# A change to a kernel

A Trainium2 kernel in Tile for eight cores. Each change is traced through the code before it is run; then its result is given, and at the end why.

## The inputs

From the reference program:

~~~python
kernel_name = 'mk_adaln_ffn_d1_seqx_r4_8b305b'
~~~

The reference program's inputs, by name, type and shape, before any split over the cores:

~~~text
x: bfloat16 [128, 64, 1024]
cond_128: bfloat16 [128, 128]
L0_cond_W0: bfloat16 [128, 128]
L0_cond_b0: bfloat16 [128]
L0_cond_W1: bfloat16 [128, 128]
L0_cond_b1: bfloat16 [128]
L0_cond_W2: bfloat16 [128, 8]
L0_cond_b2: bfloat16 [8]
L0_cond_weight: bfloat16 [8, 64, 64, 1]
L0_cond_bias_k: bfloat16 [8, 64]
L0_ffn_base_W: bfloat16 [1024, 1024]
L0_ffn_router_W: bfloat16 [8, 1024]
L0_ffn_lora_A: bfloat16 [8, 1024, 16]
L0_ffn_lora_B: bfloat16 [8, 16, 1024]
~~~

## The kernel

This version passes the check below.

~~~python
from concourse import bass, mybir
from concourse.libnrt import PhysicalAddress, get_dma_mask_from_physical, logical_to_physical_core_id
ET = mybir.EngineType
AF = mybir.ActivationFunctionType
ALU = mybir.AluOpType
AX = mybir.AxisListType
BF = mybir.dt.bfloat16
F32 = mybir.dt.float32
U32 = mybir.dt.uint32
NT = 8
KC = 8
HALF = 512
def input_shard_spec():
    mesh = ("core_a", "core_b", "hbm")
    return {"x": (mesh, None, None), "cond_128": (mesh, None)}
def kernel(tc, ins, outs):
    nc = tc.nc
    out_rows = outs[0].rearrange("b i d -> (b i) d")
    x_rows = ins["x"].rearrange("b i d -> (b i) d")
    with (
        tc.sbuf_pool(name="const", bufs=1) as cp,
        tc.sbuf_pool(name="big", bufs=4) as bp,
        tc.sbuf_pool(name="work", bufs=2) as wp,
        tc.psum_pool(name="ps_y", bufs=2) as ps_y,
        tc.psum_pool(name="ps_o", bufs=2) as ps_o,
        tc.psum_pool(name="ps_s", bufs=1) as ps_s,
    ):
        recv = [[cp.tile([128, 7, HALF], BF, name=f"recv{t}_{h}") for h in range(2)] for t in range(NT)]
        xt = [cp.tile([128, 1024], BF, name=f"xt{t}") for t in range(NT)]
        wn = [bp.tile([128, 2, 1024], BF, name=f"wn{c}", tag="big") for c in range(4)]
        wt = [cp.tile([128, KC, HALF], BF, name=f"wt{h}") for h in range(2)]
        cond = cp.tile([16, 128], BF, name="cond")
        w0 = cp.tile([128, 128], BF, name="w0")
        w1 = cp.tile([128, 128], BF, name="w1")
        w2 = cp.tile([128, 8], BF, name="w2")
        b0 = cp.tile([128, 1], BF, name="b0")
        b1 = cp.tile([128, 1], BF, name="b1")
        b2 = cp.tile([16, 8], BF, name="b2")
        w8 = cp.tile([8, 64, 2, 64], BF, name="w8")
        biask = cp.tile([8, 64], BF, name="biask")
        rt = cp.tile([8, 1024], BF, name="rt")
        la = cp.tile([128, 8, KC, 16], BF, name="la")
        lb = cp.tile([128, 1024], BF, name="lb")
        ar = cp.tile([128, KC, 136], BF, name="ar")
        ident = cp.tile([128, 128], BF, name="ident")
        iota8 = cp.tile([128, 8], F32, name="iota8")
        bd = cp.tile([128, NT, 2, 64], BF, name="bd")
        bias_bc = cp.tile([128, NT, 128], F32, name="bias_bc")
        warm = cp.tile([128, 1], F32, name="warm")
        with tc.manual_schedule():
            nc.scalar.dma_start(out=cond[:], in_=ins["cond_128"][:, :])
            nc.scalar.dma_start(out=w0[:], in_=ins["L0_cond_W0"][:, :])
            nc.sync.dma_start(out=b0[:], in_=ins["L0_cond_b0"].rearrange("(p o) -> p o", o=1))
            nc.sync.dma_start(out=w1[:], in_=ins["L0_cond_W1"][:, :])
            nc.sync.dma_start(out=b1[:], in_=ins["L0_cond_b1"].rearrange("(p o) -> p o", o=1))
            wsrc = ins["L0_ffn_base_W"].rearrange("(c p) d -> p c d", p=128)
            nc.sync.dma_start(out=wn[0][:], in_=wsrc[:, 0:2, :])
            nc.scalar.dma_start(out=w2[:], in_=ins["L0_cond_W2"][:, :])
            ksrc = ins["L0_cond_weight"].rearrange("k o i u -> k o (i u)")
            nc.sync.dma_start(out=w8[:, :, 0, :], in_=ksrc)
            nc.sync.dma_start(out=w8[:, :, 1, :], in_=ksrc)
            nc.sync.dma_start(out=wn[1][:], in_=wsrc[:, 2:4, :])
            nc.sync.dma_start(out=xt[0][:], in_=x_rows[0:128, :])
            nc.gpsimd.memset(ident[:], 0.0)
            nc.gpsimd.affine_select(out=ident[:], in_=ident[:], compare_op=ALU.not_equal, fill=1.0,
                                    base=0, pattern=[[-1, 128]], channel_multiplier=1)
            nc.gpsimd.dma_start(out=b2[:], in_=ins["L0_cond_b2"].rearrange("(u k) -> u k", u=1).to_broadcast([16, 8]))
            nc.gpsimd.dma_start(out=biask[:], in_=ins["L0_cond_bias_k"][:, :])
            nc.gpsimd.dma_start(out=rt[:], in_=ins["L0_ffn_router_W"][:, :])
            nc.gpsimd.dma_start(out=la[:], in_=ins["L0_ffn_lora_A"].rearrange("e (p k) r -> p e k r", k=KC))
            nc.gpsimd.dma_start(out=lb[:], in_=ins["L0_ffn_lora_B"].rearrange("e r d -> (e r) d"))
            nc.gpsimd.iota(iota8[:], pattern=[[1, 8]], base=0, channel_multiplier=0,
                           allow_small_or_imprecise_dtypes=True)
            nc.gpsimd.memset(bd[:], 0.0)
            nc.vector.memset(warm[:], 0.0)
            nc.scalar.activation(warm[:], warm[:], AF.Gelu)
            nc.sync.dma_start(out=wn[2][:], in_=wsrc[:, 4:6, :])
            nc.sync.dma_start(out=wn[3][:], in_=wsrc[:, 6:8, :])
            for t in range(1, NT):
                nc.sync.dma_start(out=xt[t][:], in_=x_rows[t * 128:(t + 1) * 128, :])
            pc = ps_s.tile([128, 16], BF, name="pc", tag="t")
            nc.tensor.transpose(pc[:], cond[:], ident[0:16, 0:16])
            condT = cp.tile([128, 16], BF, name="condT")
            nc.vector.tensor_copy(condT[:], pc[:])
            p1 = ps_s.tile([128, 16], F32, name="p1", tag="a")
            nc.tensor.matmul(p1[:], w0[:], condT[:], start=True, stop=True)
            h1 = cp.tile([128, 16], BF, name="h1")
            nc.scalar.activation(h1[:], p1[:], AF.Gelu, bias=b0[:])
            p2 = ps_s.tile([128, 16], F32, name="p2", tag="t")
            nc.tensor.matmul(p2[:], w1[:], h1[:], start=True, stop=True)
            h2 = cp.tile([128, 16], BF, name="h2")
            nc.scalar.activation(h2[:], p2[:], AF.Gelu, bias=b1[:])
            p3 = ps_s.tile([16, 8], F32, name="p3", tag="a")
            nc.tensor.matmul(p3[:], h2[:], w2[:], start=True, stop=True)
            lg = cp.tile([16, 8], F32, name="lg")
            nc.vector.tensor_tensor(lg[:], p3[:], b2[:], ALU.add)
            mx = cp.tile([16, 1], F32, name="mx")
            nc.vector.tensor_reduce(mx[:], lg[:], axis=AX.X, op=ALU.max)
            z = cp.tile([16, 8], F32, name="z")
            nc.vector.tensor_scalar(z[:], lg[:], mx[:], None, ALU.subtract)
            th = cp.tile([16, 8], F32, name="th")
            nc.scalar.activation(th[:], z[:], AF.Tanh, scale=0.5)
            den = cp.tile([16, 8], F32, name="den")
            nc.vector.tensor_scalar(den[:], th[:], -1.0, 1.0, ALU.mult, ALU.add)
            nc.vector.reciprocal(den[:], den[:])
            ex = cp.tile([16, 8], F32, name="ex")
            sm = cp.tile([16, 1], F32, name="sm")
            nc.vector.scalar_tensor_tensor(ex[:], th[:], 1.0, den[:], ALU.add, ALU.mult)
            nc.vector.tensor_reduce(sm[:], ex[:], axis=AX.X, op=ALU.add)
            nc.vector.reciprocal(sm[:], sm[:])
            att = cp.tile([16, 8], BF, name="att")
            nc.vector.tensor_scalar(att[:], ex[:], sm[:], None, ALU.mult)
            p4 = ps_s.tile([8, 16], BF, name="p4", tag="t")
            nc.tensor.transpose(p4[:], att[:], ident[0:16, 0:16])
            attT = cp.tile([8, 16], BF, name="attT")
            nc.vector.tensor_copy(attT[:], p4[:])
            def w_half(h):
                for c in range(4 * h, 4 * h + 4):
                    pw = ps_o.tile([128, KC, 128], BF, name="pw", tag=f"o{c % 2}")
                    src = wn[c // 2][:, c % 2, :].rearrange("p (q k) -> p k q", k=KC)
                    for k in range(KC):
                        nc.tensor.transpose(pw[:, k, :], src[:, k, :], ident[:])
                    dst = wt[h][:, :, (c % 4) * 128:(c % 4 + 1) * 128]
                    if c % 2:
                        nc.vector.tensor_copy(dst, pw[:])
                    else:
                        nc.scalar.copy(dst, pw[:])
            pg = [ps_y.tile([128, 32, 16], F32, name="pg", tag="y") for _ in range(2)]
            for o in range(64):
                nc.tensor.matmul(pg[o // 32][:, o % 32, :], w8[:, o, :, :].rearrange("k u i -> k (u i)"),
                                 attT[:], start=True, stop=True)
            for s in range(2):
                eng = nc.vector.tensor_copy if s else nc.scalar.copy
                for q in range(2):
                    eng(bd[64 * s:64 * s + 64, :, s, 32 * q:32 * q + 32],
                        pg[q][64 * s:64 * s + 64, :, :].rearrange("p o (j s) -> p s j o", s=2)[:, s])
            pb = [ps_y.tile([128, 8, 64], F32, name="pb", tag="y") for _ in range(2)]
            for b in range(16):
                nc.tensor.matmul(pb[b // 8][:, b % 8, :], attT[:, b:b + 1].to_broadcast([8, 128]), biask[:],
                                 start=True, stop=True)
            for q in range(2):
                nc.scalar.copy(bias_bc[:, 4 * q:4 * q + 4, :], pb[q][:].rearrange("p (j s) o -> p j (s o)", s=2))
            pr = ps_s.tile([128, KC, 8], BF, name="pr", tag="t")
            rsrc = rt[:].rearrange("e (q k) -> e k q", k=KC)
            for k in range(KC):
                nc.tensor.transpose(pr[:, k, :], rsrc[:, k, :], ident[0:8, 0:8])
            nc.vector.tensor_copy(ar[:, :, 128:136], pr[:])
            nc.gpsimd.tensor_copy(ar[:, :, 0:128].rearrange("p k (e r) -> p k e r", e=8),
                                  la[:].rearrange("p e k r -> p k e r"))
            yts = {}
            def mix(t):
                yt = [wp.tile([128, 4, 128], BF, name=f"yt{q}", tag=f"yt{q}") for q in range(2)]
                src = xt[t][:].rearrange("p (q k) -> p k q", k=KC)
                for q in range(2):
                    py = ps_y.tile([128, 4, 128], F32, name="py", tag="y")
                    for k in range(4):
                        nc.tensor.matmul(py[:, k, :], src[:, 4 * q + k, :], bd[:, t].rearrange("p s o -> p (s o)"),
                                         start=True, stop=True)
                    nc.vector.tensor_tensor(yt[q][:], py[:], bias_bc[:, t:t + 1, :].to_broadcast([128, 4, 128]), ALU.add)
                yts[t] = yt
            def yk(t, k):
                return yts[t][k // 4][:, k % 4, :]
            w_half(0)
            mix(0)
            ob = []
            for t in range(NT):
                if t % 2 == 0:
                    pair = bp.tile([128, 2, 2, HALF], BF, name=f"ob{t}", tag="big")
                ob.append([pair[:, t % 2, h, :] for h in range(2)])
                pa = ps_s.tile([128, 136], F32, name="pa", tag="a")
                for k in range(KC):
                    nc.tensor.matmul(pa[:], yk(t, k), ar[:, k, :], start=k == 0, stop=k == KC - 1)
                mx8 = wp.tile([128, 8], F32, name="mx8")
                nc.vector.max(mx8[:], pa[:, 128:136])
                ix8 = wp.tile([128, 8], U32, name="ix8")
                nc.vector.max_index(ix8[:], mx8[:], pa[:, 128:136])
                df = wp.tile([128, 1], F32, name="df")
                nc.vector.tensor_tensor(df[:], mx8[:, 0:1], mx8[:, 1:2], ALU.subtract)
                tn = wp.tile([128, 1], F32, name="tn")
                nc.scalar.activation(tn[:], df[:], AF.Tanh, scale=0.5)
                ixf = wp.tile([128, 2], F32, name="ixf")
                nc.vector.tensor_copy(ixf[:], ix8[:, 0:2])
                rw = wp.tile([128, 2], F32, name="rw")
                nc.vector.tensor_scalar(rw[:, 0:1], tn[:], 1.0, None, ALU.add)
                nc.vector.tensor_scalar(rw[:, 1:2], tn[:], -1.0, 1.0, ALU.mult, ALU.add)
                oh = wp.tile([128, 8], F32, name="oh")
                nc.vector.tensor_scalar(oh[:], iota8[:], ixf[:, 0:1], rw[:, 0:1], ALU.is_equal, ALU.mult)
                wd = wp.tile([128, 8], F32, name="wd")
                nc.vector.tensor_scalar(wd[:], iota8[:], ixf[:, 1:2], rw[:, 1:2], ALU.is_equal, ALU.mult)
                nc.vector.tensor_tensor(wd[:], wd[:], oh[:], ALU.add)
                ms = wp.tile([128, 8, 16], BF, name="ms")
                nc.vector.tensor_tensor(ms[:], pa[:, 0:128].rearrange("p (e r) -> p e r", e=8),
                                        wd[:].rearrange("p (e u) -> p e u", u=1).to_broadcast([128, 8, 16]), ALU.mult)
                po = [ps_o.tile([128, HALF], F32, name="po", tag=f"o{h}") for h in range(2)]
                def base(h):
                    for k in range(KC):
                        nc.tensor.matmul(po[h][:], yk(t, k), wt[h][:, k, :], start=k == 0, stop=False)
                base(0)
                pm = ps_s.tile([128, 128], BF, name="pm", tag="t")
                nc.tensor.transpose(pm[:], ms[:].rearrange("p e r -> p (e r)"), ident[:])
                mt = wp.tile([128, 128], BF, name="mt")
                nc.scalar.copy(mt[:], pm[:])
                if t == 0:
                    w_half(1)
                if t + 1 < NT:
                    mix(t + 1)
                def finish(h):
                    nc.tensor.matmul(po[h][:], mt[:], lb[:, h * HALF:(h + 1) * HALF], start=False, stop=True)
                    nc.vector.tensor_tensor(ob[t][h], po[h][:], xt[t][:, h * HALF:(h + 1) * HALF], ALU.add)
                finish(0)
                base(1)
                finish(1)
            flat = [recv[t][h][:] for t in range(NT) for h in range(2)]
            with tc.collective(replica_groups=[list(range(8))], shared_outs=flat, sems=2 * NT) as cc:
                for arm in tc.SwitchCoreId(engines=[ET.Pool, ET.SP], n=128):
                    rank = arm.logical % 8
                    def phys(r):
                        return logical_to_physical_core_id(arm.logical - rank + r, arm.node_id_4)
                    if rank:
                        pa0 = PhysicalAddress.from_phys(phys(0), node_id=arm.node_id_4)
                        mask = get_dma_mask_from_physical(int(arm) % 128, phys(0))
                        for t in range(NT):
                            for h in range(2):
                                cc.remote_dma(recv[t][h][:, rank - 1, :], ob[t][h], remote_sem=cc.sems[2 * t + h],
                                              pid=pa0.pnc, routing_id=pa0.rid, dma_engine_mask=mask)
                    else:
                        cc.wait_entry_barrier(synchronizes=flat)
                        incs = sum(get_dma_mask_from_physical(phys(r), phys(0)).bit_count() for r in range(1, 8))
                        for t in range(NT):
                            for h in range(2):
                                cols = slice(h * HALF, (h + 1) * HALF)
                                nc.sync.dma_start(out=out_rows[t * 128:(t + 1) * 128, cols], in_=ob[t][h])
                                cc.wait_inc(cc.sems[2 * t + h], incs, acquire=[recv[t][h][:]])
                                dst = out_rows.rearrange("(r t p) d -> t p r d", r=8, t=NT)[t, :, 1:8, cols]
                                nc.sync.dma_start(out=dst, in_=recv[t][h][:])
~~~

## The check

Each version is built for the chip and then run in the instruction-level simulator with its race detector on. The run must end, and the outputs must be finite and agree with the reference within bounds. A version can fail by a data race, a semaphore race, a deadlock, NaN or inf, wrong values, a read of memory that it has not written, or a refusal by the build. The simulator fills memory that was never written with NaN and refuses most reads of bytes that still belong to an earlier tile. Tile gives a tile its slot at its first write; tiles of one tag take their slots in the order in which the code first writes them, while other ready work may be reordered; a deadlock over slots is found when the kernel is built.

## Change 1, to the kernel above

~~~diff
--- before.py
+++ after.py
@@ -33,51 +33,70 @@
         w0 = cp.tile([128, 128], BF, name="w0")
         w1 = cp.tile([128, 128], BF, name="w1")
         w2 = cp.tile([128, 8], BF, name="w2")
+        w2h = cp.tile([128, 8], BF, name="w2h")
         b0 = cp.tile([128, 1], BF, name="b0")
         b1 = cp.tile([128, 1], BF, name="b1")
-        b2 = cp.tile([16, 8], BF, name="b2")
-        w8 = cp.tile([8, 64, 2, 64], BF, name="w8")
-        biask = cp.tile([8, 64], BF, name="biask")
+        b2 = cp.tile([1, 8], BF, name="b2")
+        b2h = cp.tile([1, 8], BF, name="b2h")
+        w8 = cp.tile([128, 4, 64], BF, name="w8")
+        biask = cp.tile([128, 4], BF, name="biask")
         rt = cp.tile([8, 1024], BF, name="rt")
         la = cp.tile([128, 8, KC, 16], BF, name="la")
         lb = cp.tile([128, 1024], BF, name="lb")
         ar = cp.tile([128, KC, 136], BF, name="ar")
         ident = cp.tile([128, 128], BF, name="ident")
+        ones = cp.tile([1, 16], BF, name="ones")
+        mask = cp.tile([128, 16], F32, name="mask")
         iota8 = cp.tile([128, 8], F32, name="iota8")
         bd = cp.tile([128, NT, 2, 64], BF, name="bd")
         bias_bc = cp.tile([128, NT, 128], F32, name="bias_bc")
         warm = cp.tile([128, 1], F32, name="warm")
-        with tc.manual_schedule():
-            nc.scalar.dma_start(out=cond[:], in_=ins["cond_128"][:, :])
+        flat = [recv[t][h][:] for t in range(NT) for h in range(2)]
+        with (
+            tc.manual_schedule(),
+            tc.collective(replica_groups=[list(range(8))], shared_outs=flat, sems=2 * NT) as cc,
+        ):
+            wsrc = ins["L0_ffn_base_W"].rearrange("(c p) d -> p c d", p=128)
+            nc.sync.dma_start(out=cond[:], in_=ins["cond_128"][:, :])
             nc.scalar.dma_start(out=w0[:], in_=ins["L0_cond_W0"][:, :])
-            nc.sync.dma_start(out=b0[:], in_=ins["L0_cond_b0"].rearrange("(p o) -> p o", o=1))
             nc.sync.dma_start(out=w1[:], in_=ins["L0_cond_W1"][:, :])
-            nc.sync.dma_start(out=b1[:], in_=ins["L0_cond_b1"].rearrange("(p o) -> p o", o=1))
-            wsrc = ins["L0_ffn_base_W"].rearrange("(c p) d -> p c d", p=128)
             nc.sync.dma_start(out=wn[0][:], in_=wsrc[:, 0:2, :])
-            nc.scalar.dma_start(out=w2[:], in_=ins["L0_cond_W2"][:, :])
-            ksrc = ins["L0_cond_weight"].rearrange("k o i u -> k o (i u)")
-            nc.sync.dma_start(out=w8[:, :, 0, :], in_=ksrc)
-            nc.sync.dma_start(out=w8[:, :, 1, :], in_=ksrc)
             nc.sync.dma_start(out=wn[1][:], in_=wsrc[:, 2:4, :])
             nc.sync.dma_start(out=xt[0][:], in_=x_rows[0:128, :])
+            nc.sync.dma_start(out=wn[2][:], in_=wsrc[:, 4:6, :])
+            nc.sync.dma_start(out=wn[3][:], in_=wsrc[:, 6:8, :])
+            for t in range(1, NT):
+                nc.sync.dma_start(out=xt[t][:], in_=x_rows[t * 128:(t + 1) * 128, :])
             nc.gpsimd.memset(ident[:], 0.0)
             nc.gpsimd.affine_select(out=ident[:], in_=ident[:], compare_op=ALU.not_equal, fill=1.0,
                                     base=0, pattern=[[-1, 128]], channel_multiplier=1)
-            nc.gpsimd.dma_start(out=b2[:], in_=ins["L0_cond_b2"].rearrange("(u k) -> u k", u=1).to_broadcast([16, 8]))
-            nc.gpsimd.dma_start(out=biask[:], in_=ins["L0_cond_bias_k"][:, :])
+            nc.gpsimd.dma_start(out=b0[:], in_=ins["L0_cond_b0"].rearrange("(p o) -> p o", o=1))
+            nc.gpsimd.dma_start(out=w2[:], in_=ins["L0_cond_W2"][:, :])
+            nc.gpsimd.dma_start(out=b1[:], in_=ins["L0_cond_b1"].rearrange("(p o) -> p o", o=1))
+            nc.gpsimd.dma_start(out=b2[:], in_=ins["L0_cond_b2"].rearrange("(u k) -> u k", u=1))
+            nc.gpsimd.dma_start(out=w8[:], in_=ins["L0_cond_weight"].rearrange("k (q c) i u -> (k q) c (i u)", c=4))
+            nc.gpsimd.dma_start(out=biask[:], in_=ins["L0_cond_bias_k"].rearrange("k (q c) -> (k q) c", c=4))
             nc.gpsimd.dma_start(out=rt[:], in_=ins["L0_ffn_router_W"][:, :])
             nc.gpsimd.dma_start(out=la[:], in_=ins["L0_ffn_lora_A"].rearrange("e (p k) r -> p e k r", k=KC))
             nc.gpsimd.dma_start(out=lb[:], in_=ins["L0_ffn_lora_B"].rearrange("e r d -> (e r) d"))
             nc.gpsimd.iota(iota8[:], pattern=[[1, 8]], base=0, channel_multiplier=0,
                            allow_small_or_imprecise_dtypes=True)
             nc.gpsimd.memset(bd[:], 0.0)
+            nc.gpsimd.tensor_copy(ar[:, :, 0:128].rearrange("p k (e r) -> p k e r", e=8),
+                                  la[:].rearrange("p e k r -> p k e r"))
             nc.vector.memset(warm[:], 0.0)
+            nc.vector.memset(ones[:], 1.0)
             nc.scalar.activation(warm[:], warm[:], AF.Gelu)
-            nc.sync.dma_start(out=wn[2][:], in_=wsrc[:, 4:6, :])
-            nc.sync.dma_start(out=wn[3][:], in_=wsrc[:, 6:8, :])
-            for t in range(1, NT):
-                nc.sync.dma_start(out=xt[t][:], in_=x_rows[t * 128:(t + 1) * 128, :])
+            nc.vector.tensor_reduce(mask[:], ident[:].rearrange("p (k o) -> p o k", o=16), axis=AX.X, op=ALU.add)
+            pws = {}
+            def w_t(c, pool, tag):
+                pw = pool.tile([128, KC, 128], BF, name="pw", tag=tag)
+                src = wn[c // 2][:, c % 2, :].rearrange("p (q k) -> p k q", k=KC)
+                for k in range(KC):
+                    nc.tensor.transpose(pw[:, k, :], src[:, k, :], ident[:])
+                pws[c] = pw
+            def w_e(c, eng):
+                eng(wt[c // 4][:, :, (c % 4) * 128:(c % 4 + 1) * 128], pws[c][:])
             pc = ps_s.tile([128, 16], BF, name="pc", tag="t")
             nc.tensor.transpose(pc[:], cond[:], ident[0:16, 0:16])
             condT = cp.tile([128, 16], BF, name="condT")
@@ -90,78 +109,80 @@
             nc.tensor.matmul(p2[:], w1[:], h1[:], start=True, stop=True)
             h2 = cp.tile([128, 16], BF, name="h2")
             nc.scalar.activation(h2[:], p2[:], AF.Gelu, bias=b1[:])
+            nc.vector.tensor_scalar(w2h[:], w2[:], 0.5, None, ALU.mult)
+            nc.vector.tensor_scalar(b2h[:], b2[:], 0.5, None, ALU.mult)
             p3 = ps_s.tile([16, 8], F32, name="p3", tag="a")
-            nc.tensor.matmul(p3[:], h2[:], w2[:], start=True, stop=True)
-            lg = cp.tile([16, 8], F32, name="lg")
-            nc.vector.tensor_tensor(lg[:], p3[:], b2[:], ALU.add)
-            mx = cp.tile([16, 1], F32, name="mx")
-            nc.vector.tensor_reduce(mx[:], lg[:], axis=AX.X, op=ALU.max)
-            z = cp.tile([16, 8], F32, name="z")
-            nc.vector.tensor_scalar(z[:], lg[:], mx[:], None, ALU.subtract)
+            nc.tensor.matmul(p3[:], ones[:], b2h[:], start=True, stop=False)
+            nc.tensor.matmul(p3[:], h2[:], w2h[:], start=False, stop=True)
+            w_t(0, ps_o, "o0")
+            nmx = cp.tile([16, 1], F32, name="nmx")
+            nc.vector.tensor_reduce(nmx[:], p3[:], axis=AX.X, op=ALU.max, negate=True)
             th = cp.tile([16, 8], F32, name="th")
-            nc.scalar.activation(th[:], z[:], AF.Tanh, scale=0.5)
+            nc.scalar.activation(th[:], p3[:], AF.Tanh, bias=nmx[:])
             den = cp.tile([16, 8], F32, name="den")
             nc.vector.tensor_scalar(den[:], th[:], -1.0, 1.0, ALU.mult, ALU.add)
             nc.vector.reciprocal(den[:], den[:])
             ex = cp.tile([16, 8], F32, name="ex")
             sm = cp.tile([16, 1], F32, name="sm")
-            nc.vector.scalar_tensor_tensor(ex[:], th[:], 1.0, den[:], ALU.add, ALU.mult)
-            nc.vector.tensor_reduce(sm[:], ex[:], axis=AX.X, op=ALU.add)
+            nc.vector.scalar_tensor_tensor(ex[:], th[:], 1.0, den[:], ALU.add, ALU.mult, accum_out=sm[:])
             nc.vector.reciprocal(sm[:], sm[:])
             att = cp.tile([16, 8], BF, name="att")
             nc.vector.tensor_scalar(att[:], ex[:], sm[:], None, ALU.mult)
-            p4 = ps_s.tile([8, 16], BF, name="p4", tag="t")
-            nc.tensor.transpose(p4[:], att[:], ident[0:16, 0:16])
-            attT = cp.tile([8, 16], BF, name="attT")
-            nc.vector.tensor_copy(attT[:], p4[:])
-            def w_half(h):
-                for c in range(4 * h, 4 * h + 4):
-                    pw = ps_o.tile([128, KC, 128], BF, name="pw", tag=f"o{c % 2}")
-                    src = wn[c // 2][:, c % 2, :].rearrange("p (q k) -> p k q", k=KC)
-                    for k in range(KC):
-                        nc.tensor.transpose(pw[:, k, :], src[:, k, :], ident[:])
-                    dst = wt[h][:, :, (c % 4) * 128:(c % 4 + 1) * 128]
-                    if c % 2:
-                        nc.vector.tensor_copy(dst, pw[:])
-                    else:
-                        nc.scalar.copy(dst, pw[:])
-            pg = [ps_y.tile([128, 32, 16], F32, name="pg", tag="y") for _ in range(2)]
-            for o in range(64):
-                nc.tensor.matmul(pg[o // 32][:, o % 32, :], w8[:, o, :, :].rearrange("k u i -> k (u i)"),
-                                 attT[:], start=True, stop=True)
-            for s in range(2):
-                eng = nc.vector.tensor_copy if s else nc.scalar.copy
+            w_e(0, nc.scalar.copy)
+            p4 = ps_s.tile([128, 16], F32, name="p4", tag="t")
+            nc.tensor.matmul(p4[:], att[:].rearrange("b (k u) -> b k u", u=1).to_broadcast([16, 8, 16]),
+                             ident[0:16, 0:16], start=True, stop=True)
+            ax = cp.tile([128, 16, 16], BF, name="ax")
+            nc.vector.tensor_tensor(ax[:], p4[:].rearrange("p (b u) -> p b u", u=1).to_broadcast([128, 16, 16]),
+                                    mask[:].rearrange("p (u o) -> p u o", u=1).to_broadcast([128, 16, 16]), ALU.mult)
+            w_t(1, ps_o, "o1")
+            w_e(1, nc.vector.tensor_copy)
+            pg = [ps_y.tile([128, 2, 16, 16], F32, name="pg", tag="y") for _ in range(2)]
+            for c in range(4):
+                nc.tensor.matmul(pg[c // 2][:, c % 2], w8[:, c:c + 1, :].to_broadcast([128, 2, 64]),
+                                 ax[:], start=True, stop=True)
+            pb0 = ps_s.tile([128, 4, 2, 16], F32, name="pb0", tag="a")
+            for c in range(4):
+                nc.tensor.matmul(pb0[:, c], biask[:, c:c + 1].to_broadcast([128, 128]), ax[:, 0:2, :],
+                                 start=True, stop=True)
+            bd5 = bd[:].rearrange("p j s (o c) -> p s j o c", c=4)
+            bb4 = bias_bc[:].rearrange("p j (s o c) -> p (j s) o c", s=2, c=4)
+            def put_bd(s, q, j0, j1, eng):
+                eng(bd5[64 * s:64 * s + 64, s, j0:j1, :, 2 * q:2 * q + 2],
+                    pg[q][64 * s:64 * s + 64].rearrange("p c (j s) o -> p s j o c", s=2)[:, s, j0:j1])
+            for q in range(2):
+                put_bd(0, q, 0, 1, nc.scalar.copy)
+                put_bd(1, q, 0, 1, nc.vector.tensor_copy)
+            nc.scalar.copy(bb4[:, 0:2], pb0[:].rearrange("p c b o -> p b o c"))
+            w_t(2, ps_o, "o0")
+            w_e(2, nc.scalar.copy)
+            yts = {}
+            def mix(t, pieces=1):
+                yt = [wp.tile([128, 4, 128], BF, name=f"yt{q}", tag=f"yt{q}") for q in range(2)]
+                src = xt[t][:].rearrange("p (q k) -> p k q", k=KC)
+                n = 4 // pieces
                 for q in range(2):
-                    eng(bd[64 * s:64 * s + 64, :, s, 32 * q:32 * q + 32],
-                        pg[q][64 * s:64 * s + 64, :, :].rearrange("p o (j s) -> p s j o", s=2)[:, s])
-            pb = [ps_y.tile([128, 8, 64], F32, name="pb", tag="y") for _ in range(2)]
-            for b in range(16):
-                nc.tensor.matmul(pb[b // 8][:, b % 8, :], attT[:, b:b + 1].to_broadcast([8, 128]), biask[:],
-                                 start=True, stop=True)
-            for q in range(2):
-                nc.scalar.copy(bias_bc[:, 4 * q:4 * q + 4, :], pb[q][:].rearrange("p (j s) o -> p j (s o)", s=2))
+                    py = (ps_y if t else ps_o).tile([128, 4, 128], F32, name="py", tag="y" if t else "o1")
+                    for k in range(4):
+                        nc.tensor.matmul(py[:, k, :], src[:, 4 * q + k, :], bd[:, t].rearrange("p s o -> p (s o)"),
+                                         start=True, stop=True)
+                    for i in range(0, 4, n):
+                        nc.vector.tensor_tensor(yt[q][:, i:i + n], py[:, i:i + n],
+                                                bias_bc[:, t:t + 1, :].to_broadcast([128, n, 128]), ALU.add)
+                yts[t] = yt
+            def yk(t, k):
+                return yts[t][k // 4][:, k % 4, :]
             pr = ps_s.tile([128, KC, 8], BF, name="pr", tag="t")
             rsrc = rt[:].rearrange("e (q k) -> e k q", k=KC)
             for k in range(KC):
                 nc.tensor.transpose(pr[:, k, :], rsrc[:, k, :], ident[0:8, 0:8])
             nc.vector.tensor_copy(ar[:, :, 128:136], pr[:])
-            nc.gpsimd.tensor_copy(ar[:, :, 0:128].rearrange("p k (e r) -> p k e r", e=8),
-                                  la[:].rearrange("p e k r -> p k e r"))
-            yts = {}
-            def mix(t):
-                yt = [wp.tile([128, 4, 128], BF, name=f"yt{q}", tag=f"yt{q}") for q in range(2)]
-                src = xt[t][:].rearrange("p (q k) -> p k q", k=KC)
-                for q in range(2):
-                    py = ps_y.tile([128, 4, 128], F32, name="py", tag="y")
-                    for k in range(4):
-                        nc.tensor.matmul(py[:, k, :], src[:, 4 * q + k, :], bd[:, t].rearrange("p s o -> p (s o)"),
-                                         start=True, stop=True)
-                    nc.vector.tensor_tensor(yt[q][:], py[:], bias_bc[:, t:t + 1, :].to_broadcast([128, 4, 128]), ALU.add)
-                yts[t] = yt
-            def yk(t, k):
-                return yts[t][k // 4][:, k % 4, :]
-            w_half(0)
-            mix(0)
+            mix(0, 2)
+            w_t(3, ps_o, "o0")
+            w_e(3, nc.scalar.copy)
+            for q in range(2):
+                put_bd(0, q, 1, NT, nc.scalar.copy)
+                put_bd(1, q, 1, NT, nc.scalar.copy)
             ob = []
             for t in range(NT):
                 if t % 2 == 0:
@@ -172,12 +193,12 @@
                     nc.tensor.matmul(pa[:], yk(t, k), ar[:, k, :], start=k == 0, stop=k == KC - 1)
                 mx8 = wp.tile([128, 8], F32, name="mx8")
                 nc.vector.max(mx8[:], pa[:, 128:136])
-                ix8 = wp.tile([128, 8], U32, name="ix8")
-                nc.vector.max_index(ix8[:], mx8[:], pa[:, 128:136])
                 df = wp.tile([128, 1], F32, name="df")
                 nc.vector.tensor_tensor(df[:], mx8[:, 0:1], mx8[:, 1:2], ALU.subtract)
                 tn = wp.tile([128, 1], F32, name="tn")
                 nc.scalar.activation(tn[:], df[:], AF.Tanh, scale=0.5)
+                ix8 = wp.tile([128, 8], U32, name="ix8")
+                nc.vector.max_index(ix8[:], mx8[:], pa[:, 128:136])
                 ixf = wp.tile([128, 2], F32, name="ixf")
                 nc.vector.tensor_copy(ixf[:], ix8[:, 0:2])
                 rw = wp.tile([128, 2], F32, name="rw")
@@ -191,45 +212,58 @@
                 ms = wp.tile([128, 8, 16], BF, name="ms")
                 nc.vector.tensor_tensor(ms[:], pa[:, 0:128].rearrange("p (e r) -> p e r", e=8),
                                         wd[:].rearrange("p (e u) -> p e u", u=1).to_broadcast([128, 8, 16]), ALU.mult)
-                po = [ps_o.tile([128, HALF], F32, name="po", tag=f"o{h}") for h in range(2)]
-                def base(h):
-                    for k in range(KC):
+                po = {}
+                def base(h, k0=0, k1=KC):
+                    if k0 == 0:
+                        po[h] = ps_o.tile([128, HALF], F32, name="po", tag=f"o{h}")
+                    for k in range(k0, k1):
                         nc.tensor.matmul(po[h][:], yk(t, k), wt[h][:, k, :], start=k == 0, stop=False)
                 base(0)
                 pm = ps_s.tile([128, 128], BF, name="pm", tag="t")
                 nc.tensor.transpose(pm[:], ms[:].rearrange("p e r -> p (e r)"), ident[:])
                 mt = wp.tile([128, 128], BF, name="mt")
                 nc.scalar.copy(mt[:], pm[:])
+                split = 0
                 if t == 0:
-                    w_half(1)
+                    for q in range(2):
+                        pb = ps_y.tile([128, 2, 16, 16], F32, name="pb", tag="y")
+                        for c in range(2):
+                            nc.tensor.matmul(pb[:, c], biask[:, 2 * q + c:2 * q + c + 1].to_broadcast([128, 128]),
+                                             ax[:], start=True, stop=True)
+                        nc.scalar.copy(bb4[:, 2:16, :, 2 * q:2 * q + 2],
+                                       pb[:].rearrange("p c b o -> p b o c")[:, 2:16])
+                    for c in range(4, 8):
+                        w_t(c, ps_y, "y")
+                        w_e(c, nc.vector.tensor_copy if c % 2 else nc.scalar.copy)
                 if t + 1 < NT:
                     mix(t + 1)
+                else:
+                    split = 2
+                    base(1, 0, split)
                 def finish(h):
                     nc.tensor.matmul(po[h][:], mt[:], lb[:, h * HALF:(h + 1) * HALF], start=False, stop=True)
                     nc.vector.tensor_tensor(ob[t][h], po[h][:], xt[t][:, h * HALF:(h + 1) * HALF], ALU.add)
                 finish(0)
-                base(1)
+                base(1, split, KC)
                 finish(1)
-            flat = [recv[t][h][:] for t in range(NT) for h in range(2)]
-            with tc.collective(replica_groups=[list(range(8))], shared_outs=flat, sems=2 * NT) as cc:
-                for arm in tc.SwitchCoreId(engines=[ET.Pool, ET.SP], n=128):
-                    rank = arm.logical % 8
-                    def phys(r):
-                        return logical_to_physical_core_id(arm.logical - rank + r, arm.node_id_4)
-                    if rank:
-                        pa0 = PhysicalAddress.from_phys(phys(0), node_id=arm.node_id_4)
-                        mask = get_dma_mask_from_physical(int(arm) % 128, phys(0))
-                        for t in range(NT):
-                            for h in range(2):
-                                cc.remote_dma(recv[t][h][:, rank - 1, :], ob[t][h], remote_sem=cc.sems[2 * t + h],
-                                              pid=pa0.pnc, routing_id=pa0.rid, dma_engine_mask=mask)
-                    else:
-                        cc.wait_entry_barrier(synchronizes=flat)
-                        incs = sum(get_dma_mask_from_physical(phys(r), phys(0)).bit_count() for r in range(1, 8))
-                        for t in range(NT):
-                            for h in range(2):
-                                cols = slice(h * HALF, (h + 1) * HALF)
-                                nc.sync.dma_start(out=out_rows[t * 128:(t + 1) * 128, cols], in_=ob[t][h])
-                                cc.wait_inc(cc.sems[2 * t + h], incs, acquire=[recv[t][h][:]])
-                                dst = out_rows.rearrange("(r t p) d -> t p r d", r=8, t=NT)[t, :, 1:8, cols]
-                                nc.sync.dma_start(out=dst, in_=recv[t][h][:])
+            for arm in tc.SwitchCoreId(engines=[ET.Pool, ET.SP], n=128):
+                rank = arm.logical % 8
+                def phys(r):
+                    return logical_to_physical_core_id(arm.logical - rank + r, arm.node_id_4)
+                if rank:
+                    pa0 = PhysicalAddress.from_phys(phys(0), node_id=arm.node_id_4)
+                    mask0 = get_dma_mask_from_physical(int(arm) % 128, phys(0))
+                    for t in range(NT):
+                        for h in range(2):
+                            cc.remote_dma(recv[t][h][:, rank - 1, :], ob[t][h], remote_sem=cc.sems[2 * t + h],
+                                          pid=pa0.pnc, routing_id=pa0.rid, dma_engine_mask=mask0)
+                else:
+                    cc.wait_entry_barrier(synchronizes=flat)
+                    incs = sum(get_dma_mask_from_physical(phys(r), phys(0)).bit_count() for r in range(1, 8))
+                    for t in range(NT):
+                        for h in range(2):
+                            cols = slice(h * HALF, (h + 1) * HALF)
+                            nc.sync.dma_start(out=out_rows[t * 128:(t + 1) * 128, cols], in_=ob[t][h])
+                            cc.wait_inc(cc.sems[2 * t + h], incs, acquire=[recv[t][h][:]])
+                            dst = out_rows.rearrange("(r t p) d -> t p r d", r=8, t=NT)[t, :, 1:8, cols]
+                            nc.sync.dma_start(out=dst, in_=recv[t][h][:])
~~~

### Trace

1. The diff in order.
   - Tiles: `w2h`, `b2h` [1,8], `ones` [1,16], `mask` [128,16] F32 are new; `b2` becomes [1,8], `w8` [128,4,64], `biask` [128,4].
   - `flat` and `tc.collective(...)` move to the top, around all the work; loads change queue; the `ar` copy from `la` moves up on GpSimd; `mask` is reduced from `ident`.
   - `w_half` becomes `w_t`/`w_e`, with tags o0, o1 and y.
   - Softmax: halved weights, bias through a K=1 matmul, `nmx`, `accum_out=sm[:]`.
   - `p4`, `ax`, `pg`, `pb0`, `put_bd`, `pb`: new mixing path. `mix(0, 2)` takes tag o1.
   - Expert loop: `max_index` later, `po` lazy, last trip splits `base(1)`. The mask in the arm is renamed `mask0`.

2. Loads. `"k (q c) i u -> (k q) c (i u)"` with c=4 takes o=64 as q=16, c=4. The k stride is 64 rows and q's is 4 rows, 16·4=64, so (k q) merges into 128 partitions and `w8` gets [128,4,64], every byte written. `biask` likewise gets [128,4]. `b2` gets one row of 8. The removed `w8` held 16 KiB per partition and the new one 512 bytes, so space shrinks.

3. Is `mask` right? `ident` viewed `"p (k o) -> p o k"` with o=16, summed over k (8 terms), is 1 where p mod 16 = o: p=0 gives o=0, p=17 gives o=1, p=127 gives o=15. Tile orders it behind the `affine_select` that writes `ident`.

4. Softmax. `matmul(p3[:], ones[:], b2h[:], start=True, stop=False)` puts b2/2 on 16 rows; the second adds h2·w2/2. Nothing else starts a group in that bank between them. Halving bf16 is exact for normal values. `nmx` is minus the row maximum, so `th` = tanh(p3 − max), equal to the old tanh(0.5·(lg − mx)). The maximum gives th=0; `den` = 1−th lies in 1 to 2, so no division by zero. Does `accum_out=sm[:]` add? The printed lines state no reduce operator, and the Trainium skill says only that accumulator outputs exist. A sum is the evident reading, replacing the removed `tensor_reduce` add; a different operator would scale `att` wrongly. This remains a small residue. `sm` and `nmx` are F32.

5. `p4`: stationary `att` broadcast to [16,8,16] gives M=128 with partition (k,u), moving identity [16,16]; `p4[(k,u),b]` = att[b,k]. `ax[p,b,o]` = att[b, p//16] where p mod 16 = o, else 0. This reads one PSUM and one SBUF input, within the one-PSUM-input limit of the Trainium skill's PSUM page. Values are already bf16, so `ax` is exact.

6. `pg`: for c, `w8[:, c:c+1, :].to_broadcast([128,2,64])` is K=128, M=128; moving `ax` is N=256. Output [b,o] = Σ_k W[k,4o+c,i]·att[b,k]. Tile [128,2,16,16] F32 is 2·256·4 = 2048 bytes, one bank. The second `start=True` clears bits over the bank, not data, as the PSUM page says, and neither half accumulates further, so the first half stays.

7. `put_bd`: destination `bd5[64s.., s, j0:j1, :, 2q:2q+2]` is [64, j, 16, 2] at column 4o+c, c=2q..2q+1. Source `"p c (j s) o -> p s j o c"` gives the same shape with b=2j+s. For s=1, q=1, j=7: b=15, columns 4o+2 and 4o+3. Each operand has at most three free dims. Calls with j 0:1 then 1:8 cover all eight; off-diagonal blocks keep the `memset` zeros. In the j 0:1 calls ScalarE and VectorE touch one bank in partitions 0–63 and 64–127, different quadrants, and Tile tracks the bank besides.

8. Bias. `pb0[:, c]` is [2,16] for b=0,1, copied to `bb4[:, 0:2]`, which is j=0. Later `pb` for q=0 and 1 covers c=0,1 and 2,3, copied to `bb4[:, 2:16, ...]`, j=1..7. `mix(0)` reads only j=0 and `mix(1)` comes after the `pb` copies. Every byte is written before its read.

9. PSUM slots: y 2, o0 2, o1 2, t 1, a 1: eight banks. Can in-order engines wedge?
   - Tag a: p1, p3, pb0, pa. p3's readers (`nmx`, `th`) are ahead of pb0; the pb0 copy is ahead of pa.
   - Tag t: pc, p2, p4, pr, pm, each read before the next write.
   - o0: pw0, pw2, pw3, po[0]; o1: pw1, py, py, po[1]. The third o1 tile needs `w_e(1)`, issued earlier.
   - y: two `pg`, then pb, pb, pw4..7, then py. `pb` needs the `pg` readers, the j 1..8 `put_bd` calls before the loop.
   No wait points forward.

10. `wt`: `base(0)` at t=0 reads wt[0], filled by `w_e(0..3)` ahead of it; `base(1)` reads wt[1], filled by `w_e(4..7)` in the t=0 branch. The `wn` slots are reused by `ob` under tag "big": ob0 takes wn[0]'s slot after `w_t(1)`, and ob6 takes wn[3]'s after `w_t(7)`.

11. Last trip: split=2, `base(1,0,2)` creates po[1] with start at k=0; `finish(0)` writes another bank; `base(1,2,8)` continues without recreating, and `finish(1)` stops it. Middle trip t=3: split=0, `base(1,0,8)` creates it. The group order is intact.

12. Moving `max_index` behind `df` and `tn` changes no producer: it reads `mx8` and `pa`, both written before.

13. Collective. Could entering early let a peer write `recv` while its bytes serve something else? Each `recv` is its own name in a bufs=1 pool, and no other tile shares it; only remote data goes in. `wait_entry_barrier(synchronizes=flat)` and `wait_inc(..., incs, acquire=...)` stay as they were, with one semaphore per (t,h). `ob` writes precede the sends inside the same context. The `mask` tile is not shadowed, as the arm uses `mask0`. Whether the builder restricts local work inside the context is not shown.

14. Weighing: no fault is found. The riskiest new access is the `pg` to `bd` gather, closed by `bd5[64 * s:64 * s + 64, s, j0:j1, :, 2 * q:2 * q + 2]` matching the source index for index. The residue is the `accum_out` operator and the early collective. The forecast is a pass.

Verdict before the run: it passes the check (chance of passing: 83 in 100).

### Result

The version was refused by the build.

~~~text
AssertionError: matmul: the stationary operand (lhsT) lowers to [[8, 16], [1, 8], [0, 16]], which must be a [K, M] pattern with exactly one free dimension (got 3 dims including the partition dim); slice or rearrange lhsT so its free dims merge (the compiler back end: "RHS AP can only have one free dimension")
~~~

## Trying a fix

The message's pattern is the `p4` stationary operand: `att` is [16,8], and `to_broadcast([16, 8, 16])` gives [8,16] for partitions, [1,8] for k and [0,16] for u. Steps 1 and 0 cannot merge, so two free dims remain where one is allowed. The change set this off by broadcasting inside the matmul. The same slip stands in `w8[:, c:c+1, :].to_broadcast([128, 2, 64])`, whose free dims are [0,2] and [1,64]; `biask[:, c:c+1].to_broadcast([128, 128])` is one dim, [0,128], and stays. A repair can store both repeats in SBUF: `att` as [16,8,16], written by its existing `tensor_scalar` from a broadcast `ex`, and `w8` as [128,4,2,64], loaded by two DMAs like the original kernel's. Both then flatten to 128 contiguous columns, and the new mixing path stays.

~~~diff
--- before.py
+++ after.py
@@ -39,5 +39,5 @@
         b2 = cp.tile([1, 8], BF, name="b2")
         b2h = cp.tile([1, 8], BF, name="b2h")
-        w8 = cp.tile([128, 4, 64], BF, name="w8")
+        w8 = cp.tile([128, 4, 2, 64], BF, name="w8")
         biask = cp.tile([128, 4], BF, name="biask")
         rt = cp.tile([8, 1024], BF, name="rt")
@@ -75,5 +75,7 @@
             nc.gpsimd.dma_start(out=b1[:], in_=ins["L0_cond_b1"].rearrange("(p o) -> p o", o=1))
             nc.gpsimd.dma_start(out=b2[:], in_=ins["L0_cond_b2"].rearrange("(u k) -> u k", u=1))
-            nc.gpsimd.dma_start(out=w8[:], in_=ins["L0_cond_weight"].rearrange("k (q c) i u -> (k q) c (i u)", c=4))
+            ksrc = ins["L0_cond_weight"].rearrange("k (q c) i u -> (k q) c (i u)", c=4)
+            nc.gpsimd.dma_start(out=w8[:, :, 0, :], in_=ksrc)
+            nc.gpsimd.dma_start(out=w8[:, :, 1, :], in_=ksrc)
             nc.gpsimd.dma_start(out=biask[:], in_=ins["L0_cond_bias_k"].rearrange("k (q c) -> (k q) c", c=4))
             nc.gpsimd.dma_start(out=rt[:], in_=ins["L0_ffn_router_W"][:, :])
@@ -127,9 +129,10 @@
             nc.vector.scalar_tensor_tensor(ex[:], th[:], 1.0, den[:], ALU.add, ALU.mult, accum_out=sm[:])
             nc.vector.reciprocal(sm[:], sm[:])
-            att = cp.tile([16, 8], BF, name="att")
-            nc.vector.tensor_scalar(att[:], ex[:], sm[:], None, ALU.mult)
+            att = cp.tile([16, 8, 16], BF, name="att")
+            nc.vector.tensor_scalar(att[:], ex[:].rearrange("b (k u) -> b k u", u=1).to_broadcast([16, 8, 16]),
+                                    sm[:], None, ALU.mult)
             w_e(0, nc.scalar.copy)
             p4 = ps_s.tile([128, 16], F32, name="p4", tag="t")
-            nc.tensor.matmul(p4[:], att[:].rearrange("b (k u) -> b k u", u=1).to_broadcast([16, 8, 16]),
+            nc.tensor.matmul(p4[:], att[:].rearrange("b k u -> b (k u)"),
                              ident[0:16, 0:16], start=True, stop=True)
             ax = cp.tile([128, 16, 16], BF, name="ax")
@@ -140,5 +143,5 @@
             pg = [ps_y.tile([128, 2, 16, 16], F32, name="pg", tag="y") for _ in range(2)]
             for c in range(4):
-                nc.tensor.matmul(pg[c // 2][:, c % 2], w8[:, c:c + 1, :].to_broadcast([128, 2, 64]),
+                nc.tensor.matmul(pg[c // 2][:, c % 2], w8[:, c, :, :].rearrange("k u i -> k (u i)"),
                                  ax[:], start=True, stop=True)
             pb0 = ps_s.tile([128, 4, 2, 16], F32, name="pb0", tag="a")
~~~

Both stationary operands become [K, 128] with one free dim, and every value and rounding stays, since `att` is still rounded to bf16 once. `w8` grows from 512 to 1024 bytes per partition and `att` from 16 to 256, far below the 16 KiB that the old `w8` took. The added DMA writes bytes disjoint from the first. What remains is what the refusal may have hidden: the operator of `accum_out`, `negate=True`, and the collective entered early. Chance of passing: 80 in 100.

The patched version passed the check.

The run confirms that the build takes both flattened operands and that `accum_out`, `negate=True` and the early collective pass the check; the patched version was not run on a chip. No run tested the `w8` hunks alone, so their need rests on the rule. The patch cures the fault for the check and adds no order for its own sake. It gives up the single `w8` load and the compact `att` and `w8` tiles; the new mixing path stays.

## Why change 1 failed

The deciding rule comes from the message: outside DoubleRow mode, a matmul's stationary operand must lower to a [K, M] pattern with exactly one free dimension, its free dims merged, however many elements the free dims hold together. Before the change the doubled `w8` tile protected the `pg` matmul, since its two copies lay side by side in each row and merged, and `att` entered its transpose as a plain [16, 8] tile with one free dim.

On a chip. The build refuses this version, so no program exists and nothing reaches a chip.

The trace in hindsight. Step 5 went wrong. It quoted the shape [16,8,16], said that it "gives M=128 with partition (k,u)", and checked only the VectorE operands of the next instruction; that the free dims of lhsT merge was assumed. Step 6 did the same with the broadcast `w8`, taking M=128 from the element count.

The code printed before the change held the contrast: `w8[:, o, :, :].rearrange("k u i -> k (u i)")` flattened a tile that really held two copies, loaded by two DMAs from `ksrc`, and `attT[:, b:b + 1].to_broadcast([8, 128])` had a single free dim. Writing out steps and counts for each stationary operand would have shown the difference.

Step 4 understates what is known of accumulator outputs: the Trainium skill's page on advanced engine details gives VectorE an accumulator per partition, meant for a fused tensor-scalar and reduce. The residue of steps 4 and 13, the operator of `accum_out` and local work inside the collective context, did no harm in the patched version's run.

To carry over. When a change feeds a broadcast or rearranged view as a matmul's stationary operand, write out its step and count pairs and check that the free dims merge into one; a matching M is not enough.
